# A change to a kernel

A Trainium2 kernel in raw Bass. Each change is traced through the code before it is run; then its result is given, and at the end why.

## The inputs

From the reference program:

~~~python
kernel_name = 'mk_sandwich_d1_jaxref_r8_3863aa'
_drawn_inputs = setup_inputs
def setup_inputs(seed: int=0):
    np.random.seed(seed)
    _w = jnp.asarray
    def _L0_attn_setup():
        import jax, jax.numpy as jnp
        import numpy as np
        D_MODEL = 128
        N_HEADS = 16
        D_HEAD = 64
        BATCH = 4
        SEQ = 256
        NEG = -1000000000.0
        key = jax.random.key(seed)
        k1, k2, k3, k4, k5 = jax.random.split(key, 5)
        x = jax.random.normal(k1, (BATCH, SEQ, D_MODEL), dtype=jnp.float32)
        std = 0.02
        wq = jax.random.normal(k2, (N_HEADS, D_HEAD, D_MODEL), dtype=jnp.float32) * std
        wk = jax.random.normal(k3, (N_HEADS, D_HEAD, D_MODEL), dtype=jnp.float32) * std
        wv = jax.random.normal(k4, (N_HEADS, D_HEAD, D_MODEL), dtype=jnp.float32) * std
        wo = jax.random.normal(k5, (D_MODEL, N_HEADS * D_HEAD), dtype=jnp.float32) * std
        return {'x': x, 'wq': wq, 'wk': wk, 'wv': wv, 'wo': wo}
    _L0_attn_in = _L0_attn_setup()
    def _L0_ffn_setup():
        import jax, jax.numpy as jnp
        import numpy as np
        DIM = 128
        HIDDEN = 384
        SCALE = 1.0 / 127.0
        def _dequant(w_int, dtype):
            return w_int.astype(dtype) * jnp.asarray(SCALE, dtype)
        key = jax.random.key(seed)
        k_x, k_g, k_u, k_d = jax.random.split(key, 4)
        x = jax.random.normal(k_x, (4, 256, DIM), dtype=jnp.float32)
        w_gate = jax.random.randint(k_g, (HIDDEN, DIM), -127, 128, dtype=jnp.int32)
        w_up = jax.random.randint(k_u, (HIDDEN, DIM), -127, 128, dtype=jnp.int32)
        w_down = jax.random.randint(k_d, (DIM, HIDDEN), -127, 128, dtype=jnp.int32)
        return {'x': x, 'w_gate': w_gate, 'w_up': w_up, 'w_down': w_down}
    _L0_ffn_in = _L0_ffn_setup()
    _d = {'L0_attn_x': _L0_attn_in['x'], 'L0_attn_wq': _L0_attn_in['wq'], 'L0_attn_wk': _L0_attn_in['wk'], 'L0_attn_wv': _L0_attn_in['wv'], 'L0_attn_wo': _L0_attn_in['wo'], 'L0_ffn_w_gate': _L0_ffn_in['w_gate'], 'L0_ffn_w_up': _L0_ffn_in['w_up'], 'L0_ffn_w_down': _L0_ffn_in['w_down']}
    _x0 = _d['L0_attn_x']
    _d['L0_attn_x'] = jax.random.normal(jax.random.fold_in(jax.random.key(seed), 1), (4, 1024, 128), dtype=_x0.dtype)
    del _x0
    return _d
def setup_inputs(seed=0):
    import zlib
    import numpy as np
    out = dict(_drawn_inputs(seed))
    spreads = {}
    factors = {}
    for name, (base, spread) in spreads.items():
        noise = np.random.default_rng([zlib.crc32(name.encode()), seed]).standard_normal(out[name].shape)
        drawn = base * np.exp(spread * noise) if base else spread * noise
        out[name] = jnp.asarray(drawn.astype(out[name].dtype))
    for name, factor in factors.items():
        out[name] = (out[name] * factor).astype(out[name].dtype)
    return out
~~~

## The kernel

This version passes the check below.

~~~python
import numpy as np
import concourse.bass as bass
import concourse.mybir as mybir
from concourse.alu_op_type import AluOpType as ALU
from contextlib import ExitStack
F32 = mybir.dt.float32
F16 = mybir.dt.float16
BF16 = mybir.dt.bfloat16
I32 = mybir.dt.int32
ACT = mybir.ActivationFunctionType
AX_X = mybir.AxisListType.X
P = 128
SEQS, SEQ, DIM = 4, 1024, 128
HEADS, HEAD = 16, 64
HID = 384
PAIRS = HEADS // 2
BLOCKS = SEQ // P
CH = 512
HB = HID // P
EPS = 1e-5
W_SCALE = 64.0
Q_EVAC = 1.0 / (W_SCALE * 8)
K_EVAC = 1.0 / W_SCALE
ATT_EPS = EPS * (W_SCALE * W_SCALE) ** 2
FFN_DIV = 127.0
def step_groups(i):
    blocks = [(h, t) for h in range(2) for t in range(i + 1)]
    return [blocks[c:c + 4] for c in range(0, len(blocks), 4)]
STEPS = 2 * BLOCKS
GROUPS = [(s, blk) for s in range(STEPS) for blk in step_groups(s % BLOCKS)]
NG = len(GROUPS)
STEP_GROUPS = [[g for g in range(NG) if GROUPS[g][0] == s] for s in range(STEPS)]
POOL_GROUPS = [g for g in range(NG) if g % 4 == 2]
LAG = 1
BODY_TASKS = [
    ("q", 0, 0), None, ("k", 0, 0), ("q", 0, 1), ("k", 0, 1), ("o", 0, 0), ("v", 0, 0), ("v", 0, 1),
    ("q", 1, 0), ("o", 0, 1), ("k", 1, 0), ("q", 1, 1), ("k", 1, 1), ("o", 1, 0), ("v", 1, 0), ("v", 1, 1),
    ("o", 1, 1),
]
TASK_NO = {t: n for n, t in enumerate([t for t in BODY_TASKS if t])}
BODY_TASK_COUNT = len(TASK_NO)
W_TASKS = 8 + 3
X_TASKS = SEQS * SEQ // CH
FIRST_TASKS = (("q", 0), ("k", 0), ("q", 1), ("k", 1), ("v", 0), ("v", 1))
PRE_TASKS = W_TASKS + X_TASKS + len(FIRST_TASKS)
STACK_DMAS = 12
FFN_TASKS = 2
def build(nc, x, wq, wk, wv, wo, wg, wu, wd, out):
    ctx = ExitStack()
    def sb(name, shape, dt):
        return ctx.enter_context(nc.sbuf_tensor(name, shape, dt))
    def pb(name, shape, dt):
        return ctx.enter_context(nc.psum_tensor(name, shape, dt))
    def sem(name):
        return ctx.enter_context(nc.semaphore(name))
    with ctx:
        x_sb = sb("x_sb", [P, SEQS * BLOCKS, DIM], F32)
        xT_hi = sb("xT_hi", [P, SEQS * SEQ], F16)
        xT_lo = sb("xT_lo", [P, SEQS * SEQ], F16)
        f_int = sb("f_int", [P, 3, HB * P], I32)
        wT_hi = sb("wT_hi", [P, 4, PAIRS * P], F16)
        wT_lo = sb("wT_lo", [P, 4, PAIRS * P], F16)
        fT = sb("fT", [P, 3, HB * P], F16)
        ident = sb("ident", [P, P], F32)
        ident_bf = sb("ident_bf", [P, P], BF16)
        causal = sb("causal", [P, P], BF16)
        zeros = sb("zeros", [P, CH], F16)
        minus_half = sb("minus_half", [P, 8], F32)
        q_hi = sb("q_hi", [P, SEQ], F16)
        q_lo = sb("q_lo", [P, SEQ], F16)
        k_hi = sb("k_hi", [P, SEQ], F16)
        k_lo = sb("k_lo", [P, SEQ], F16)
        q_st = sb("q_st", [P, 2, 2, SEQ], F16)
        kh_st = sb("kh_st", [P, 2, 2, SEQ], F16)
        kl_st = sb("kl_st", [P, 2, 2, SEQ], F16)
        v_hi = sb("v_hi", [P, 2, SEQ], F16)
        v_lo = sb("v_lo", [P, 2, SEQ], F16)
        probs = sb("probs", [P, 2, 2, SEQ], F32)
        negmax = sb("negmax", [P, 4, 2], F32)
        rowsum = sb("rowsum", [P, 4, 2], F32)
        recip = sb("recip", [P, 4, 2], F32)
        pT_hi = sb("pT_hi", [P, 4, CH], F16)
        pT_lo = sb("pT_lo", [P, 4, CH], F16)
        pT_f = sb("pT_f", [P, 2, CH], F32)
        o_n = sb("o_n", [P, BLOCKS, P], F32)
        stage = sb("stage", [P, 2, CH], F32)
        oT_hi = sb("oT_hi", [P, PAIRS * SEQ], F16)
        oT_lo = sb("oT_lo", [P, PAIRS * SEQ], F16)
        w_raw = oT_hi[:, :].bitcast(F32).rearrange("p (w r d) -> p w r d", w=4, r=PAIRS)
        f_raw = oT_lo[:, 0:2 * 3 * HB * P].bitcast(F32).rearrange("p (w c) -> p w c", w=3)
        bst = sb("bst", [P, 8, 6], F32)
        mv = sb("mv", [P, 8, 2], F32)
        veps = sb("veps", [P, 8], F32)
        rstd = sb("rstd", [P, 8], F32)
        yn = sb("yn", [P, 8, DIM], F32)
        x1 = sb("x1", [P, 8, DIM], F32)
        x1n = sb("x1n", [P, 8, DIM], F32)
        x1T_hi = sb("x1T_hi", [P, SEQ], F16)
        x1T_lo = sb("x1T_lo", [P, SEQ], F16)
        t_f = sb("t_f", [P, 2, CH], F32)
        g_f = sb("g_f", [P, 2, CH], F32)
        h_f = sb("h_f", [P, 2, CH], F32)
        h_hi = sb("h_hi", [P, 2, HB, CH], F16)
        h_lo = sb("h_lo", [P, 2, HB, CH], F16)
        scores = pb("scores", [P, 2, SEQ], F32)
        pT = pb("pT", [P, 2, CH], F32)
        o_ps = pb("o_ps", [P, CH], F32)
        misc = pb("misc", [P, CH], F32)
        dma_w = sem("dma_w")
        dma_f = sem("dma_f")
        dma_x = [sem(f"dma_x{i}") for i in range(4)]
        dma_out = sem("dma_out")
        stacked = [sem("stacked0"), sem("stacked1")]
        const_made = sem("const_made")
        const_ready = sem("const_ready")
        f_cast = sem("f_cast")
        ln_x_stats = sem("ln_x_stats")
        ln_x_aggr = sem("ln_x_aggr")
        ln_x_veps = sem("ln_x_veps")
        ln_x_rstd = sem("ln_x_rstd")
        ln_x_done = sem("ln_x_done")
        bank_filled = sem("bank_filled")
        staged = sem("staged")
        hi_split = sem("hi_split")
        split_done = sem("split_done")
        scores_ready = sem("scores_ready")
        max_ready = sem("max_ready")
        probs_ready = sem("probs_ready")
        pT_filled = sem("pT_filled")
        pT_copied = sem("pT_copied")
        lo_by_vector = sem("lo_by_vector")
        lo_by_pool = sem("lo_by_pool")
        pv_done = sem("pv_done")
        recip_ready = sem("recip_ready")
        o_ready = sem("o_ready")
        y_ready = sem("y_ready")
        st1, ag1, ve1, rs1, yn1_done, x1_done = [sem(n) for n in ("st1", "ag1", "ve1", "rs1", "yn1_done", "x1_done")]
        st2, ag2, ve2, rs2, x1n_done = [sem(n) for n in ("st2", "ag2", "ve2", "rs2", "x1n_done")]
        st3, ag3, ve3, rs3, yn3_done, res_done = [sem(n) for n in ("st3", "ag3", "ve3", "rs3", "yn3_done", "res_done")]
        gu_ready, t_ready, g_ready, h_ready, hh_ready, hl_ready, z_ready = [sem(n) for n in (
            "gu_ready", "t_ready", "g_ready", "h_ready", "hh_ready", "hl_ready", "z_ready")]
        held = sem("held")
        RING = 4
        def task_count(n, seq, t):
            return n * BODY_TASK_COUNT + seq * FFN_TASKS + (PRE_TASKS + t + 1)
        pool_before = [len([q for q in POOL_GROUPS if q < g]) for g in range(NG + 1)]
        vec_before = [g - pool_before[g] for g in range(NG + 1)]
        def hi_count(n, seq, pools, tasks):
            return n * (len(POOL_GROUPS) + BODY_TASK_COUNT) + seq * FFN_TASKS + (PRE_HI + pools + tasks)
        PRE_HI = PRE_TASKS - 3
        def group_lo_ready(eng, n, g, before=0):
            if g < 0:
                g += NG
                if g in POOL_GROUPS:
                    eng.wait_ge(lo_by_pool, n * len(POOL_GROUPS) + (pool_before[g + 1] - len(POOL_GROUPS)) + 2)
                else:
                    eng.wait_ge(lo_by_vector, n * (NG - len(POOL_GROUPS)) + (vec_before[g + 1] - vec_before[NG]) + 2)
            elif g in POOL_GROUPS:
                eng.wait_ge(lo_by_pool, n * len(POOL_GROUPS) + pool_before[g + 1] + 2)
            else:
                eng.wait_ge(lo_by_vector, n * (NG - len(POOL_GROUPS)) + vec_before[g + 1] + 2)
        def hold(eng, semaphore, count):
            eng.wait_ge(semaphore, count)
            eng.sem_inc(held, 1)
        block = ctx.enter_context(nc.Block())
        @block.sync
        def _(sp):
            xv = x.rearrange("b (k p) d -> p (b k) d", p=P)
            for i in range(4):
                sp.dma_start(x_sb[:, i * 8:(i + 1) * 8, :], xv[:, i * 8:(i + 1) * 8, :]).then_inc(dma_x[i], 16)
                if i == 0:
                    for w, src in enumerate((wq, wk, wv)):
                        sp.dma_start(w_raw[:, w, :, :],
                                     src.rearrange("(r a) e d -> (a e) r d", a=2)).then_inc(dma_w, 16)
                    sp.dma_start(w_raw[:, 3, :, :], wo.rearrange("d (r c) -> d r c", c=P)).then_inc(dma_w, 16)
                    sp.dma_start(f_int[:, 0, :].rearrange("p (r d) -> p r d", d=DIM),
                                 wg.rearrange("(r p) d -> p r d", p=P)).then_inc(dma_f, 16)
                    sp.dma_start(f_int[:, 1, :].rearrange("p (r d) -> p r d", d=DIM),
                                 wu.rearrange("(r p) d -> p r d", p=P)).then_inc(dma_f, 16)
                    sp.dma_start(f_int[:, 2, :], wd).then_inc(dma_f, 16)
            def stack(buf, q_done, k_done):
                sp.wait_ge(split_done, q_done)
                for h in range(2):
                    rows = slice(h * HEAD, (h + 1) * HEAD)
                    sp.dma_start(q_st[0:HEAD, buf, h, :], q_hi[rows, :]).then_inc(stacked[buf], 16)
                    sp.dma_start(q_st[HEAD:P, buf, h, :], q_lo[rows, :]).then_inc(stacked[buf], 16)
                sp.wait_ge(split_done, k_done)
                for h in range(2):
                    rows = slice(h * HEAD, (h + 1) * HEAD)
                    for dst, src in ((kh_st, k_hi), (kl_st, k_lo)):
                        sp.dma_start(dst[0:HEAD, buf, h, :], src[rows, :]).then_inc(stacked[buf], 16)
                        sp.dma_start(dst[HEAD:P, buf, h, :], src[rows, :]).then_inc(stacked[buf], 16)
            stack(0, PRE_TASKS - 3, PRE_TASKS - 2)
            with sp.Fori(0, SEQS) as seq:
                with sp.Fori(0, SEQS) as j:
                    n = sp.snap(seq * 4 + j)
                    for u in range(2):
                        hold(sp, scores_ready, n * 2 * STEPS + (2 * BLOCKS * u + 1))
                        stack(1 - u, task_count(n, seq, TASK_NO[("q", u, 1)]), task_count(n, seq, TASK_NO[("k", u, 1)]))
                sp.wait_ge(res_done, seq * 2 + 2)
                sp.dma_start(out[bass.ds(seq, 1), :, :].rearrange("b (k p) d -> p (b k) d", p=P),
                             x_sb[:, bass.ds(seq * BLOCKS, BLOCKS), :]).then_inc(dma_out, 16)
            sp.wait_ge(dma_out, 16 * SEQS)
        @block.tensor
        def _(pe):
            mm = nc.tensor.matmul
            def task(count, before, fill):
                if before is not None:
                    pe.wait_ge(staged, before)
                fill().then_inc(bank_filled, 1)
            def transposes(srcs):
                def fill():
                    for c, s in enumerate(srcs):
                        last = nc.tensor.transpose(misc[:, c * P:(c + 1) * P], s, ident[:, :])
                    return last
                return fill
            def proj(kind, pair, seq, half):
                col = pair * P
                def fill():
                    if kind != "v":
                        w = "qk".index(kind)
                        rhs = (xT_hi[:, bass.ds(seq * SEQ + half * CH, CH)], xT_lo[:, bass.ds(seq * SEQ + half * CH, CH)])
                        lhs = (wT_hi[:, w, bass.ds(col, P)], wT_lo[:, w, bass.ds(col, P)])
                        mm(misc[:, :], lhs[0], rhs[0], start=True, stop=False)
                        mm(misc[:, :], lhs[0], rhs[1], start=False, stop=False)
                        return mm(misc[:, :], lhs[1], rhs[0], start=False, stop=True)
                    for c in range(4):
                        o = misc[:, c * P:(c + 1) * P]
                        tok = bass.ds(seq * SEQ + half * CH + c * P, P)
                        mm(o, xT_hi[:, tok], wT_hi[:, 2, bass.ds(col, P)], start=True, stop=False)
                        mm(o, xT_hi[:, tok], wT_lo[:, 2, bass.ds(col, P)], start=False, stop=False)
                        last = mm(o, xT_lo[:, tok], wT_hi[:, 2, bass.ds(col, P)], start=False, stop=True)
                    return last
                return fill
            def step_scores(s, h):
                buf, i = (s // BLOCKS) % 2, s % BLOCKS
                keys = (i + 1) * P
                q = q_st[:, buf, h, i * P:(i + 1) * P]
                for c0 in range(0, keys, CH):
                    c1 = min(c0 + CH, keys)
                    o = scores[:, h, c0:c1]
                    mm(o, q, kh_st[:, buf, h, c0:c1], start=True, stop=False)
                    mm(o, q, kl_st[:, buf, h, c0:c1], start=False, stop=(c1 < keys))
                mm(scores[:, h, i * P:keys], ident_bf[:, :], causal[:, :], start=False,
                   stop=True).then_inc(scores_ready, 1)
            done = 0
            pe.wait_ge(const_ready, 1)
            pe.wait_ge(dma_w, 64)
            for w in range(4):
                for half in range(2):
                    task(None, done if done else None, transposes(
                        [w_raw[:, w, half * 4 + c, :] for c in range(4)]))
                    done += 1
            pe.wait_ge(f_cast, 3)
            for f in range(3):
                task(None, done, transposes([f_raw[:, f, c * P:(c + 1) * P] for c in range(HB)]))
                done += 1
            for g in range(X_TASKS):
                pe.wait_ge(ln_x_done, g + 1)
                task(None, done, transposes([x1n[:, (g % 2) * 4 + c, :] for c in range(4)]))
                done += 1
            pe.wait_ge(split_done, W_TASKS + X_TASKS)
            for kind, half in FIRST_TASKS:
                task(None, done, proj(kind, 0, 0, half))
                done += 1
            pe.wait_ge(stacked[0], 16 * STACK_DMAS)
            step_scores(0, 0)
            step_scores(0, 1)
            pe.sem_inc(pv_done, RING)
            pe.sem_inc(lo_by_vector, 2)
            pe.sem_inc(lo_by_pool, 2)
            pe.sem_inc(pT_copied, 2)
            pe.sem_inc(o_ready, 1)
            pe.sem_inc(pT_filled, 1)
            pe.sem_inc(y_ready, 1)
            with pe.Fori(0, SEQS) as seq:
                with pe.Fori(0, SEQS) as j:
                    n = pe.snap(seq * 4 + j)
                    task_no = 0
                    def pv(g):
                        s, blocks = GROUPS[g]
                        buf, i = (s // BLOCKS) % 2, s % BLOCKS
                        group_lo_ready(pe, n, g)
                        if g == STEP_GROUPS[s][0]:
                            pe.wait_ge(o_ready, n * STEPS + (s + 1))
                        for c, (h, t) in enumerate(blocks):
                            o = o_ps[:, h * HEAD:(h + 1) * HEAD]
                            col = slice(c * P, (c + 1) * P)
                            vs = slice(t * P + h * HEAD, t * P + (h + 1) * HEAD)
                            mm(o, pT_hi[:, g % RING, col], v_hi[:, buf, vs], start=(t == 0), stop=False)
                            mm(o, pT_hi[:, g % RING, col], v_lo[:, buf, vs], start=False, stop=False)
                            last = mm(o, pT_lo[:, g % RING, col], v_hi[:, buf, vs], start=False, stop=(t == i))
                        last.then_inc(pv_done, 1)
                    for s in range(STEPS):
                        u, i = s // BLOCKS, s % BLOCKS
                        nxt = s + 1
                        if nxt % BLOCKS == 0:
                            pe.wait_ge(stacked[1 - u], n * 16 * STACK_DMAS + (u + 1) * 16 * STACK_DMAS)
                        pe.wait_ge(probs_ready, n * 2 * STEPS + (2 * s + 1))
                        step_scores(nxt, 0)
                        t = BODY_TASKS[s]
                        if t:
                            kind, uu, half = t
                            if kind == "o":
                                pe.wait_ge(o_ready, n * STEPS + (uu * BLOCKS + half * 4 + 4 + 1))
                                fill = transposes([o_n[:, half * 4 + c, :] for c in range(4)])
                            else:
                                gp = n * 2 + (u + 1)
                                fill = proj(kind, gp % PAIRS, (gp // PAIRS) % SEQS, half)
                            task(None, task_count(n, seq, task_no - 1), fill)
                            task_no += 1
                        if i in (0, 4):
                            pe.wait_ge(split_done, task_count(n, seq, TASK_NO[("v", 0, i // 4)] if u else i // 4 - 2))
                        for g in STEP_GROUPS[s]:
                            pe.wait_ge(probs_ready, n * 2 * STEPS + (2 * s + 1 + GROUPS[g][1][-1][0]))
                            prev = g - 2
                            if (prev % NG) in POOL_GROUPS:
                                pe.wait_ge(pT_copied, n * NG + (prev + 1 + 2))
                            else:
                                group_lo_ready(pe, n, prev)
                            for c, (h, t) in enumerate(GROUPS[g][1]):
                                last = nc.tensor.transpose(pT[:, g % 2, c * P:(c + 1) * P],
                                                           probs[:, s % 2, h, t * P:(t + 1) * P], ident[:, :])
                            last.then_inc(pT_filled, 1)
                            if g >= LAG:
                                pv(g - LAG)
                            if g == STEP_GROUPS[s][0]:
                                pe.wait_ge(probs_ready, n * 2 * STEPS + (2 * s + 2))
                                step_scores(nxt, 1)
                    for g in range(NG - LAG, NG):
                        pv(g)
                    pe.wait_ge(o_ready, n * STEPS + (STEPS + 1))
                    task(None, task_count(n, seq, task_no - 1), transposes([o_n[:, 4 + c, :] for c in range(4)]))
                    task_no += 1
                    assert task_no == BODY_TASK_COUNT
                nb = pe.snap(seq * 4 + 4)
                pe.wait_ge(split_done, nb * BODY_TASK_COUNT + seq * FFN_TASKS + PRE_TASKS)
                pe.wait_ge(probs_ready, nb * 2 * STEPS + 2)
                for half in range(2):
                    for c in range(4):
                        tok = half * CH + c * P
                        o = scores[:, 0, half * CH + c * P:half * CH + (c + 1) * P]
                        for r in range(PAIRS):
                            w = slice(r * P, (r + 1) * P)
                            a = slice(r * SEQ + tok, r * SEQ + tok + P)
                            mm(o, oT_hi[:, a], wT_hi[:, 3, w], start=(r == 0), stop=False)
                            mm(o, oT_hi[:, a], wT_lo[:, 3, w], start=False, stop=False)
                            last = mm(o, oT_lo[:, a], wT_hi[:, 3, w], start=False, stop=(r == PAIRS - 1))
                    last.then_inc(y_ready, 1)
                for half in range(2):
                    pe.wait_ge(x1n_done, seq * 2 + half + 1)
                    task(None, nb * BODY_TASK_COUNT + seq * FFN_TASKS + (PRE_TASKS + half),
                         transposes([x1n[:, half * 4 + c, :] for c in range(4)]))
                for c in range(2 * HB):
                    half, hb = c // HB, c % HB
                    bank = 1 - c % 2
                    if hb == 0:
                        pe.wait_ge(split_done, nb * BODY_TASK_COUNT + seq * FFN_TASKS + (PRE_TASKS + half + 1))
                    if c >= 2:
                        pe.wait_ge(h_ready, seq * 2 * HB + c - 1)
                    elif c == 1:
                        pe.wait_ge(yn1_done, seq * 2 + 2)
                    for m in range(2):
                        o = scores[:, bank, m * CH:(m + 1) * CH]
                        w = fT[:, m, hb * P:(hb + 1) * P]
                        mm(o, w, x1T_hi[:, half * CH:(half + 1) * CH], start=True, stop=False)
                        last = mm(o, w, x1T_lo[:, half * CH:(half + 1) * CH], start=False, stop=True)
                    last.then_inc(gu_ready, 1)
                for half in range(2):
                    pe.wait_ge(hl_ready, seq * 2 * HB + (half + 1) * HB)
                    for c in range(4):
                        o = pT[:, half, c * P:(c + 1) * P]
                        col = slice(c * P, (c + 1) * P)
                        for hb in range(HB):
                            w = fT[:, 2, hb * P:(hb + 1) * P]
                            mm(o, h_hi[:, half, hb, col], w, start=(hb == 0), stop=False)
                            last = mm(o, h_lo[:, half, hb, col], w, start=False, stop=(hb == HB - 1))
                    last.then_inc(z_ready, 1)
                pe.wait_ge(yn3_done, seq * 2 + 2)
        @block.scalar
        def _(act):
            def copy_task(count_filled, slot, cols, scale, free):
                act.wait_ge(bank_filled, count_filled)
                if free is not None:
                    act.wait_ge(split_done, free)
                nc.scalar.activation(stage[:, slot, 0:cols], misc[:, 0:cols], ACT.Copy, scale=scale).then_inc(staged, 1)
            def task_copy(n, seq, t, kind):
                scale = {"q": Q_EVAC, "k": K_EVAC, "v": 1.0, "o": 1.0}[kind]
                copy_task(task_count(n, seq, t), (PRE_TASKS + t) % 2, CH, scale, task_count(n, seq, t - 2))
            def exp(n, s, first=False):
                def head(h):
                    i = s % BLOCKS
                    keys = (i + 1) * P
                    if first:
                        act.wait_ge(max_ready, h + 1)
                    else:
                        act.wait_ge(max_ready, n * 2 * STEPS + (2 * s + h + 1))
                        if h == 0:
                            act.wait_ge(pT_filled, n * NG + (STEP_GROUPS[s - 2][-1] + 1 + 1 if s >= 2 else 1))
                    nc.scalar.activation(probs[:, s % 2, h, 0:keys], scores[:, h, 0:keys], ACT.Exp,
                                         bias=negmax[:, s % 4, h:h + 1],
                                         accum_out=rowsum[:, s % 4, h:h + 1]).then_inc(probs_ready, 1)
                return head
            done = 0
            for w in range(4):
                for half in range(2):
                    copy_task(done + 1, done % 2, CH, W_SCALE, done - 1 if done >= 2 else None)
                    done += 1
            for f in range(3):
                copy_task(done + 1, done % 2, HB * P, 1.0, done - 1)
                done += 1
            for g in range(X_TASKS):
                copy_task(done + 1, done % 2, CH, 1.0, done - 1)
                done += 1
            for kind, half in FIRST_TASKS:
                scale = {"q": Q_EVAC, "k": K_EVAC, "v": 1.0}[kind]
                copy_task(done + 1, done % 2, CH, scale, done - 1)
                done += 1
            first = exp(None, 0, first=True)
            first(0)
            first(1)
            with act.Fori(0, SEQS) as seq:
                with act.Fori(0, SEQS) as j:
                    n = act.snap(seq * 4 + j)
                    task_no = 0
                    def group_copy(g):
                        cols = len(GROUPS[g][1]) * P
                        act.wait_ge(pT_filled, n * NG + (g + 1 + 1))
                        if g in POOL_GROUPS:
                            k = pool_before[g]
                            act.wait_ge(lo_by_pool, n * len(POOL_GROUPS) + (k + 1))
                            nc.scalar.copy(pT_f[:, k % 2, 0:cols], pT[:, g % 2, 0:cols]).then_inc(pT_copied, 1)
                        else:
                            act.wait_ge(pv_done, n * NG + (g + 1))
                            nc.scalar.copy(pT_hi[:, g % RING, 0:cols], pT[:, g % 2, 0:cols]).then_inc(pT_copied, 1)
                    for s in range(STEPS):
                        nxt = exp(n, s + 1)
                        gs = STEP_GROUPS[s]
                        group_copy(gs[0])
                        nxt(0)
                        for g in gs[1:3]:
                            group_copy(g)
                        nxt(1)
                        for g in gs[3:]:
                            group_copy(g)
                        if BODY_TASKS[s]:
                            task_copy(n, seq, task_no, BODY_TASKS[s][0])
                            task_no += 1
                    task_copy(n, seq, task_no, "o")
                    task_no += 1
                nb = act.snap(seq * 4 + 4)
                for half in range(2):
                    t = nb * BODY_TASK_COUNT + seq * FFN_TASKS + (PRE_TASKS + half)
                    copy_task(t + 1, (PRE_TASKS + half) % 2, CH, 1.0, t - 1)
                for c in range(2 * HB):
                    act.wait_ge(gu_ready, seq * 2 * HB + c + 1)
                    if c >= 2:
                        act.wait_ge(g_ready, seq * 2 * HB + c - 1)
                    nc.scalar.activation(t_f[:, c % 2, :], scores[:, 1 - c % 2, 0:CH], ACT.Tanh,
                                         scale=0.5 / FFN_DIV).then_inc(t_ready, 1)
        @block.vector
        def _(dve):
            tt, ts = nc.vector.tensor_tensor, nc.vector.tensor_scalar
            def row_max(n, s):
                def head(h):
                    keys = (s % BLOCKS + 1) * P
                    if n is None:
                        dve.wait_ge(scores_ready, h + 1)
                    else:
                        dve.wait_ge(scores_ready, n * 2 * STEPS + (2 * s + h + 1))
                    nc.vector.tensor_reduce(negmax[:, s % 4, h:h + 1], scores[:, h, 0:keys], AX_X, ALU.max,
                                            negate=True).then_inc(max_ready, 1)
                return head
            for g in range(X_TASKS):
                if g % 2 == 0:
                    dve.wait_ge(dma_x[g // 2], 16)
                for c in range(4):
                    last = nc.vector.bn_stats(bst[:, (g % 2) * 4 + c, :], x_sb[:, g * 4 + c, :])
                last.then_inc(ln_x_stats, 1)
                dve.wait_ge(ln_x_stats, g + 1)
                if g >= 2:
                    dve.wait_ge(ln_x_rstd, g - 1)
                for c in range(4):
                    last = nc.vector.bn_aggr(mv[:, (g % 2) * 4 + c, :], bst[:, (g % 2) * 4 + c, :])
                last.then_inc(ln_x_aggr, 1)
                dve.wait_ge(ln_x_rstd, g + 1)
                dve.wait_ge(ln_x_aggr, g + 1)
                if g >= 2:
                    dve.wait_ge(bank_filled, W_TASKS + g - 1)
                for c in range(4):
                    k = (g % 2) * 4 + c
                    last = ts(x1n[:, k, :], x_sb[:, g * 4 + c, :], mv[:, k, 0:1], rstd[:, k:k + 1],
                              ALU.subtract, ALU.mult)
                last.then_inc(ln_x_done, 1)
            row_max(None, 0)(0)
            row_max(None, 0)(1)
            with dve.Fori(0, SEQS) as seq:
                with dve.Fori(0, SEQS) as j:
                    n = dve.snap(seq * 4 + j)
                    def group_lo(g):
                        if g in POOL_GROUPS:
                            return
                        cols = len(GROUPS[g][1]) * P
                        dve.wait_ge(pT_copied, n * NG + (g + 1 + 2))
                        tt(pT_lo[:, g % RING, 0:cols], pT[:, g % 2, 0:cols], pT_hi[:, g % RING, 0:cols],
                           ALU.subtract).then_inc(lo_by_vector, 1)
                    def reciprocal(s):
                        dve.wait_ge(probs_ready, n * 2 * STEPS + (2 * s + 2))
                        nc.vector.reciprocal(recip[:, s % 4, :], rowsum[:, s % 4, :]).then_inc(recip_ready, 1)
                    def normalise(s):
                        dve.wait_ge(recip_ready, n * STEPS + (s + 1))
                        dve.wait_ge(pv_done, n * NG + (STEP_GROUPS[s][-1] + 1 + RING))
                        if s % 4 == 0:
                            u, half = s // BLOCKS, (s % BLOCKS) // 4
                            before = (0, half) if u == 1 else None
                            if before:
                                dve.wait_ge(bank_filled, task_count(n, seq, TASK_NO[("o",) + before]))
                            else:
                                dve.wait_ge(bank_filled, task_count(n, seq, -1))
                        tt(o_n[:, s % BLOCKS, :].rearrange("p (h e) -> p h e", h=2),
                           o_ps[:, 0:P].rearrange("p (h e) -> p h e", h=2),
                           recip[:, s % 4, :].unsqueeze(2).to_broadcast([P, 2, HEAD]), ALU.mult).then_inc(o_ready, 1)
                    for s in range(STEPS):
                        nxt = row_max(n, s + 1)
                        gs = STEP_GROUPS[s]
                        nxt(0)
                        if s:
                            reciprocal(s - 1)
                        group_lo(gs[0])
                        if s:
                            normalise(s - 1)
                        nxt(1)
                        for g in gs[1:]:
                            group_lo(g)
                    reciprocal(STEPS - 1)
                    normalise(STEPS - 1)
                def layernorm_stats(count, stats, aggr, k0, src, free=None):
                    for c in range(4):
                        last = nc.vector.bn_stats(bst[:, k0 + c, :], src(c))
                    last.then_inc(stats, 1)
                    hold(dve, stats, count)
                    for c in range(4):
                        last = nc.vector.bn_aggr(mv[:, k0 + c, :], bst[:, k0 + c, :])
                    last.then_inc(aggr, 1)
                def apply_norm(done, dst, k0, src):
                    for c in range(4):
                        k = k0 + c
                        last = ts(dst[:, k, :], src(c), mv[:, k, 0:1], rstd[:, k:k + 1], ALU.subtract, ALU.mult)
                    last.then_inc(done, 1)
                def y_block(half):
                    return lambda c: scores[:, 0, half * CH + c * P:half * CH + (c + 1) * P]
                for half in range(2):
                    dve.wait_ge(y_ready, seq * 2 + (half + 1 + 1))
                    layernorm_stats(seq * 2 + half + 1, st1, ag1, half * 4, y_block(half))
                for half in range(2):
                    dve.wait_ge(rs1, seq * 2 + half + 1)
                    dve.wait_ge(ag1, seq * 2 + half + 1)
                    apply_norm(yn1_done, yn, half * 4, y_block(half))
                for half in range(2):
                    dve.wait_ge(x1_done, seq * 2 + half + 1)
                    layernorm_stats(seq * 2 + half + 1, st2, ag2, half * 4, lambda c: x1[:, half * 4 + c, :])
                for half in range(2):
                    dve.wait_ge(rs2, seq * 2 + half + 1)
                    dve.wait_ge(ag2, seq * 2 + half + 1)
                    apply_norm(x1n_done, x1n, half * 4, lambda c: x1[:, half * 4 + c, :])
                for c in range(2 * HB):
                    k = seq * 2 * HB + c + 1
                    bank = 1 - c % 2
                    dve.wait_ge(t_ready, k)
                    nc.vector.scalar_tensor_tensor(out=g_f[:, c % 2, :], in0=t_f[:, c % 2, :], scalar=1.0,
                                                   in1=scores[:, bank, 0:CH], op0=ALU.add,
                                                   op1=ALU.mult).then_inc(g_ready, 1)
                    dve.wait_ge(g_ready, k)
                    if c >= 2:
                        dve.wait_ge(hl_ready, k - 2)
                    nc.vector.scalar_tensor_tensor(out=h_f[:, c % 2, :], in0=scores[:, bank, CH:2 * CH],
                                                   scalar=0.5 / (FFN_DIV * FFN_DIV), in1=g_f[:, c % 2, :],
                                                   op0=ALU.mult, op1=ALU.mult).then_inc(h_ready, 1)
                def z_block(half):
                    return lambda c: pT[:, half, c * P:(c + 1) * P]
                for half in range(2):
                    dve.wait_ge(z_ready, seq * 2 + half + 1)
                    layernorm_stats(seq * 2 + half + 1, st3, ag3, half * 4, z_block(half))
                for half in range(2):
                    dve.wait_ge(rs3, seq * 2 + half + 1)
                    dve.wait_ge(ag3, seq * 2 + half + 1)
                    apply_norm(yn3_done, yn, half * 4, z_block(half))
        @block.gpsimd
        def _(pool):
            gp = nc.gpsimd
            hi_done = [0]
            gp.memset(ident[:, :], 0.0)
            gp.memset(ident_bf[:, :], 0.0)
            gp.memset(causal[:, :], 0.0)
            gp.memset(zeros[:, :], 0.0)
            gp.memset(minus_half[:, :], -0.5).then_inc(const_made, 1)
            pool.wait_ge(const_made, 1)
            for m in (ident, ident_bf):
                gp.affine_select(out=m[:, :], in_=m[:, :], compare_op=ALU.not_equal, fill=1.0, base=0,
                                 pattern=[[-1, P]], channel_multiplier=1)
            gp.affine_select(out=causal[:, :], in_=causal[:, :], compare_op=ALU.is_ge, fill=-1e30, base=0,
                             pattern=[[-1, P]], channel_multiplier=1).then_inc(const_ready, 1)
            pool.wait_ge(dma_f, 48)
            for f in range(3):
                gp.tensor_copy(f_raw[:, f, :], f_int[:, f, :]).then_inc(f_cast, 1)
            def split(src, hi, lo, hi_count, moving=False):
                pool.sem_inc(held, 1)
                if moving:
                    gp.tensor_tensor(hi, src, zeros[:, :], ALU.add).then_inc(hi_split, 1)
                else:
                    gp.tensor_scalar(hi, src, 1.0, 0.0, ALU.mult, ALU.add).then_inc(hi_split, 1)
                pool.wait_ge(hi_split, hi_count)
                return gp.tensor_tensor(lo, src, hi, ALU.subtract)
            def make_rstd(count, aggr, veps_sem, rs_sem, k0, eps):
                hold(pool, aggr, count)
                gp.tensor_scalar(veps[:, k0:k0 + 4], mv[:, k0:k0 + 4, 1], eps, None, ALU.add).then_inc(veps_sem, 1)
                pool.wait_ge(veps_sem, count)
                gp.tensor_tensor(rstd[:, k0:k0 + 4], veps[:, k0:k0 + 4], minus_half[:, 0:4],
                                 ALU.pow).then_inc(rs_sem, 1)
            done = 0
            for w in range(4):
                for half in range(2):
                    pool.wait_ge(staged, done + 1)
                    dst = slice(half * CH, (half + 1) * CH)
                    split(stage[:, done % 2, :], wT_hi[:, w, dst], wT_lo[:, w, dst], done + 1).then_inc(split_done, 1)
                    done += 1
            hi_done = done
            for f in range(3):
                pool.wait_ge(staged, done + 1)
                gp.tensor_scalar(fT[:, f, :], stage[:, done % 2, 0:HB * P], 1.0, 0.0, ALU.mult,
                                 ALU.add).then_inc(split_done, 1)
                done += 1
            for g in range(X_TASKS + 1):
                if g < X_TASKS:
                    make_rstd(g + 1, ln_x_aggr, ln_x_veps, ln_x_rstd, (g % 2) * 4, EPS)
                if g >= 1:
                    pool.wait_ge(staged, done + 1)
                    dst = slice((g - 1) * CH, g * CH)
                    hi_done += 1
                    split(stage[:, done % 2, :], xT_hi[:, dst], xT_lo[:, dst], hi_done).then_inc(split_done, 1)
                    done += 1
            for kind, half in FIRST_TASKS:
                pool.wait_ge(staged, done + 1)
                hi, lo = {"q": (q_hi, q_lo), "k": (k_hi, k_lo), "v": (v_hi[:, 0, :], v_lo[:, 0, :])}[kind]
                dst = slice(half * CH, (half + 1) * CH)
                hi_done += 1
                split(stage[:, done % 2, :], hi[:, dst], lo[:, dst], hi_done).then_inc(split_done, 1)
                done += 1
            assert done == PRE_TASKS and hi_done == PRE_HI
            with pool.Fori(0, SEQS) as seq:
                with pool.Fori(0, SEQS) as j:
                    n = pool.snap(seq * 4 + j)
                    task_no = 0
                    pools = 0
                    def split_task(t, pools):
                        kind, uu, half = [b for b in BODY_TASKS if b][t]
                        pool.wait_ge(staged, task_count(n, seq, t))
                        src = stage[:, (PRE_TASKS + t) % 2, :]
                        if kind == "o":
                            if uu == 0:
                                pool.wait_ge(y_ready, seq * 2 + 1)
                            dst = bass.ds(j * 2 * SEQ + (uu * SEQ + half * CH), CH)
                            hi, lo = oT_hi[:, dst], oT_lo[:, dst]
                        else:
                            dst = slice(half * CH, (half + 1) * CH)
                            if kind == "v":
                                hi, lo = v_hi[:, 1 - uu, dst], v_lo[:, 1 - uu, dst]
                                if half == 0:
                                    pool.wait_ge(pv_done, n * NG + (NG // 2 * uu + RING))
                            else:
                                a, b = {"q": (q_hi, q_lo), "k": (k_hi, k_lo)}[kind]
                                hi, lo = a[:, dst], b[:, dst]
                                if half == 0:
                                    pool.wait_ge(stacked[uu], (n + 1) * 16 * STACK_DMAS)
                        split(src, hi, lo, hi_count(n, seq, pools, t + 1), kind == "o").then_inc(split_done, 1)
                    for s in range(STEPS):
                        for g in STEP_GROUPS[s]:
                            if g in POOL_GROUPS:
                                cols = len(GROUPS[g][1]) * P
                                pool.wait_ge(pT_copied, n * NG + (g + 1 + 2))
                                pool.wait_ge(pv_done, n * NG + (g + 1))
                                pools += 1
                                split(pT_f[:, (pools - 1) % 2, 0:cols], pT_hi[:, g % RING, 0:cols],
                                      pT_lo[:, g % RING, 0:cols],
                                      hi_count(n, seq, pools, task_no)).then_inc(lo_by_pool, 1)
                        if BODY_TASKS[s]:
                            split_task(task_no, pools)
                            task_no += 1
                    split_task(task_no, pools)
                    task_no += 1
                nb = pool.snap(seq * 4 + 4)
                for half in range(2):
                    make_rstd(seq * 2 + half + 1, ag1, ve1, rs1, half * 4, ATT_EPS)
                for half in range(2):
                    pool.wait_ge(yn1_done, seq * 2 + half + 1)
                    gp.tensor_tensor(x1[:, half * 4:half * 4 + 4, :],
                                     x_sb[:, bass.ds(seq * 8 + half * 4, 4), :],
                                     yn[:, half * 4:half * 4 + 4, :], ALU.add).then_inc(x1_done, 1)
                for half in range(2):
                    make_rstd(seq * 2 + half + 1, ag2, ve2, rs2, half * 4, EPS)
                for half in range(2):
                    pool.wait_ge(staged, nb * BODY_TASK_COUNT + seq * FFN_TASKS + (PRE_TASKS + half + 1))
                    dst = slice(half * CH, (half + 1) * CH)
                    split(stage[:, (PRE_TASKS + half) % 2, :], x1T_hi[:, dst], x1T_lo[:, dst],
                          hi_count(nb, seq, 0, half + 1)).then_inc(split_done, 1)
                for c in range(2 * HB):
                    half, hb = c // HB, c % HB
                    k = seq * 2 * HB + c + 1
                    hold(pool, h_ready, k)
                    gp.tensor_scalar(h_hi[:, half, hb, :], h_f[:, c % 2, :], 1.0, 0.0, ALU.mult,
                                     ALU.add).then_inc(hh_ready, 1)
                    pool.wait_ge(hh_ready, k)
                    gp.tensor_tensor(h_lo[:, half, hb, :], h_f[:, c % 2, :], h_hi[:, half, hb, :],
                                     ALU.subtract).then_inc(hl_ready, 1)
                for half in range(2):
                    make_rstd(seq * 2 + half + 1, ag3, ve3, rs3, half * 4, EPS * FFN_DIV * FFN_DIV)
                for half in range(2):
                    hold(pool, yn3_done, seq * 2 + half + 1)
                    gp.tensor_tensor(x_sb[:, bass.ds(seq * BLOCKS + half * 4, 4), :], x1[:, half * 4:half * 4 + 4, :],
                                     yn[:, half * 4:half * 4 + 4, :], ALU.add).then_inc(res_done, 1)
_INS = ["L0_attn_x", "L0_attn_wq", "L0_attn_wk", "L0_attn_wv", "L0_attn_wo",
        "L0_ffn_w_gate", "L0_ffn_w_up", "L0_ffn_w_down"]
def kernel(**inputs):
    import concourse.bacc as _bacc
    from concourse.bass_utils import run_bass_kernel_spmd as _run
    nc = _bacc.Bacc("TRN2", target_bir_lowering=False, num_devices=1)
    arrays, args = {}, []
    for name in _INS:
        a = np.ascontiguousarray(inputs[name])
        arrays[f"in_{name}"] = a
        args.append(nc.dram_tensor(f"in_{name}", a.shape, mybir.dt.from_np(a.dtype), kind="ExternalInput").ap())
    out = nc.dram_tensor("out_0", (SEQS, SEQ, DIM), F32, kind="ExternalOutput").ap()
    build(nc, *args, out)
    r = _run(nc, [arrays], core_ids=[0])
    return r.results[0]["out_0"]
~~~

## The check

Each version is built for the chip and then run in the instruction-level simulator with its race detector on. The run must end, and the outputs must be finite and agree with the reference within bounds. A version can fail by a data race, a semaphore race, a deadlock, NaN or inf, wrong values, a read of memory that it has not written, or a refusal by the build. The simulator fills memory that was never written with NaN and refuses most reads of bytes that still belong to an earlier tile. The race detector takes semaphore waits and drains, with what follows from them, as order. Queue order serves between TensorE's matmuls and transposes, except in the row-tile case below; on another engine it does not order a compute instruction's write after an earlier compute instruction's read, whatever the distance. It also counts as data races, when nothing orders them, two engines on one PSUM bank and 32-partition quadrant, reads included; two matmuls from different row tiles of one tiling mode into one bank and quadrant; and two Pool instructions in which different Q7 cores both read or both write the same 16 partitions, the cores being counted from each operand's start partition. A wait on an engine's compute instruction covers its earlier compute instructions. Most reads of SBUF or PSUM bytes last written under another tensor's name are refused, padding included.

## Change 1, to the kernel above

~~~diff
--- before.py
+++ after.py
@@ -30,11 +30,13 @@
 GROUPS = [(s, blk) for s in range(STEPS) for blk in step_groups(s % BLOCKS)]
 NG = len(GROUPS)
 STEP_GROUPS = [[g for g in range(NG) if GROUPS[g][0] == s] for s in range(STEPS)]
+LAST_GROUPS = [gs[-1] for gs in STEP_GROUPS]
 POOL_GROUPS = [g for g in range(NG) if g % 4 == 2]
-LAG = 1
+RING = 8
+LAG = 3
 BODY_TASKS = [
-    ("q", 0, 0), None, ("k", 0, 0), ("q", 0, 1), ("k", 0, 1), ("o", 0, 0), ("v", 0, 0), ("v", 0, 1),
-    ("q", 1, 0), ("o", 0, 1), ("k", 1, 0), ("q", 1, 1), ("k", 1, 1), ("o", 1, 0), ("v", 1, 0), ("v", 1, 1),
+    ("q", 0, 0), ("k", 0, 0), ("q", 0, 1), ("k", 0, 1), ("v", 0, 0), ("o", 0, 0), ("v", 0, 1), None,
+    ("q", 1, 0), ("k", 1, 0), ("q", 1, 1), ("o", 0, 1), ("k", 1, 1), ("o", 1, 0), ("v", 1, 0), ("v", 1, 1),
     ("o", 1, 1),
 ]
 TASK_NO = {t: n for n, t in enumerate([t for t in BODY_TASKS if t])}
@@ -79,8 +81,8 @@
         negmax = sb("negmax", [P, 4, 2], F32)
         rowsum = sb("rowsum", [P, 4, 2], F32)
         recip = sb("recip", [P, 4, 2], F32)
-        pT_hi = sb("pT_hi", [P, 4, CH], F16)
-        pT_lo = sb("pT_lo", [P, 4, CH], F16)
+        pT_hi = sb("pT_hi", [P, RING, CH], F16)
+        pT_lo = sb("pT_lo", [P, RING, CH], F16)
         pT_f = sb("pT_f", [P, 2, CH], F32)
         o_n = sb("o_n", [P, BLOCKS, P], F32)
         stage = sb("stage", [P, 2, CH], F32)
@@ -97,9 +99,9 @@
         x1n = sb("x1n", [P, 8, DIM], F32)
         x1T_hi = sb("x1T_hi", [P, SEQ], F16)
         x1T_lo = sb("x1T_lo", [P, SEQ], F16)
-        t_f = sb("t_f", [P, 2, CH], F32)
-        g_f = sb("g_f", [P, 2, CH], F32)
-        h_f = sb("h_f", [P, 2, CH], F32)
+        t_f = probs[:, 1, 0, :].rearrange("p (a c) -> p a c", a=2)
+        g_f = probs[:, 1, 1, :].rearrange("p (a c) -> p a c", a=2)
+        h_f = o_n[:, :, :].rearrange("p (a k) c -> p a (k c)", a=2)
         h_hi = sb("h_hi", [P, 2, HB, CH], F16)
         h_lo = sb("h_lo", [P, 2, HB, CH], F16)
         scores = pb("scores", [P, 2, SEQ], F32)
@@ -140,7 +142,6 @@
         gu_ready, t_ready, g_ready, h_ready, hh_ready, hl_ready, z_ready = [sem(n) for n in (
             "gu_ready", "t_ready", "g_ready", "h_ready", "hh_ready", "hl_ready", "z_ready")]
         held = sem("held")
-        RING = 4
         def task_count(n, seq, t):
             return n * BODY_TASK_COUNT + seq * FFN_TASKS + (PRE_TASKS + t + 1)
         pool_before = [len([q for q in POOL_GROUPS if q < g]) for g in range(NG + 1)]
@@ -522,18 +523,17 @@
                            recip[:, s % 4, :].unsqueeze(2).to_broadcast([P, 2, HEAD]), ALU.mult).then_inc(o_ready, 1)
                     for s in range(STEPS):
                         nxt = row_max(n, s + 1)
-                        gs = STEP_GROUPS[s]
                         nxt(0)
-                        if s:
-                            reciprocal(s - 1)
-                        group_lo(gs[0])
-                        if s:
-                            normalise(s - 1)
-                        nxt(1)
-                        for g in gs[1:]:
+                        reciprocal(s)
+                        for g in STEP_GROUPS[s]:
+                            if g >= LAG and g - LAG in LAST_GROUPS:
+                                normalise(GROUPS[g - LAG][0])
                             group_lo(g)
-                    reciprocal(STEPS - 1)
-                    normalise(STEPS - 1)
+                            if g == STEP_GROUPS[s][0]:
+                                nxt(1)
+                    for g in range(NG - LAG, NG):
+                        if g in LAST_GROUPS:
+                            normalise(GROUPS[g][0])
                 def layernorm_stats(count, stats, aggr, k0, src, free=None):
                     for c in range(4):
                         last = nc.vector.bn_stats(bst[:, k0 + c, :], src(c))
~~~

### Trace

1. The diff, in order.
 - Module level: `LAST_GROUPS` is new, `RING` moves there and goes 4 to 8, and `LAG` goes 1 to 3.
 - `BODY_TASKS` is reordered, with `None` now at index 7.
 - `pT_hi` and `pT_lo` get `RING` slots.
 - `t_f` and `g_f` become views of `probs[:, 1, 0]` and `probs[:, 1, 1]`; `h_f` becomes a view of `o_n`.
 - The local `RING` goes.
 - Vector loop: `reciprocal(s)` runs in step s, and `normalise` is placed by group, three groups late.

2. Group numbers. Steps 0..7 hold 1,1,2,2,3,3,4,4 groups, which is 20, so NG=40. Last groups are 0,1,3,5,8,11,15,19, then 20,21,23,25,28,31,35,39. NG % RING = 0, so slots continue across bodies. There are 10 pool groups, an even number, so `pT_f` parity also holds.

3. Does the ring protect its slots? PE adds `pe.sem_inc(pv_done, RING)` = 8. The copy waits `pv_done >= n*NG+(g+1)`, so for g=8, n=0 it needs 9, which is pv(0) done. For g=39 it needs 40, which is pv(31), the same slot 7. The Pool waits the same count before writing `pT_hi`. Vector writes `pT_lo` after `pT_copied`, which follows the ACT wait. `normalise` uses `+1 + RING` and the v split uses `+ RING`; both follow the constant. A slot's user eight groups later is of the same kind, since 8 % 4 = 0.

4. Can LAG 3 deadlock? In iteration g, PE waits for group g-2 to free its pT bank, transposes, then runs pv(g-3). Vector in iteration g runs normalise when g-3 is last, needing pv(g-3), which needs lo(g-3). For g=22: pv(19), normalise(7), then g=23 runs pv(20) on `o_ready >= n*16+9`. The tail runs pv(37), pv(38), pv(39), and vector's tail loop finds 39. The 16 last groups each get one normalise: sources 0..36 in the loop and 39 after it. ACT's copy of g into `pT_hi` needs pv(g-8), issued at g-5. No cycle forms.

5. Do the o tasks find `o_n` finished without a cycle?
 - ("o",0,0) at s=5 waits for o_ready 5, which is normalise(3), made at g=8 in step 4.
 - ("o",0,1) at s=11 waits for 9, which is normalise(7), at g=22 in step 10.
 - ("o",1,0) at s=13 waits for 13, which is normalise(11), at g=28 in step 12.
 - The last waits for 17 after the tail pv.

 The old index 9 for ("o",0,1) would have stalled at step 9, but it has moved. In reverse, normalise(8) at g=23 waits for `bank_filled` of o(0,0), issued at s=5. Normalise(12) at g=31, step 13, waits for o(0,1), issued at s=11. Normalise(0) and (4) wait for `task_count(n, seq, -1)`, all earlier tasks. These are met and protect the writes.

6. Other tasks. The tasks number 0..15: q,k,q,k,v,o,v,q,k,q,o,k,o,v,v,o. The tokens before index 8 use u=0 and the rest u=1, so `gp` gives 2n+1 and 2n+2 as before. k(0,1) at s=3 lets SP stack buffer 1, needed at s=7; k(1,1) at s=12 serves s=15. q(1,0) on Pool waits for stacked[1], already filled by SP. v(0,·) are tasks 4 and 6, waited for by PE at s=8 and s=12 through `TASK_NO`. For u=0, `i//4 - 2` = -2 gives the count through task 14, which is v(1,1), so only o(1,1) is left out. v(1,0) at s=14 waits for pv(19), issued at g=22. Pool's `hi_count` uses running counters in program order, so it survives the reordering. One task per step still holds: 15 in the loop and one in the tail.

7. Is the `recip` ring of 4 deep enough? reciprocal(s) overwrites the slot normalise(s-4) read, and vector queue order alone does not settle a write after a read. Worst case s=11: normalise(7) is in step 10; PE waits for its o_ready at g=23 before issuing scores(12,0), and vector's `nxt(0)` waits for those scores before reciprocal(11). For s=4: normalise(0) is at g=3, PE consumes it before pv(1) at g=4 in step 3, then scores(5,0). For s=3 in the next body: normalise(15) was awaited by the tail's `STEPS + 1`. Ordered in each case. `rowsum`: exp(s) follows `max_ready` of s, and that row_max follows reciprocal(s-4) on vector, covered by the completion wait.

8. Can reciprocal(s) in step s hang? It waits for probs_ready 2s+2, which is exp(s,1), in ACT's iteration s-1. That needs row_max(s,1), already issued in vector's iteration s-1, and copies that depend on nothing vector has yet to do. For s=0, n=0 the value 2 comes from the two prologue exps.

9. The `t_f`/`g_f` alias. At a sequence's end, exp of step 16 has filled `probs` slot 0, which the next sequence's step 0 needs; slot 1 belonged to step 15. ACT's Tanh waits for `gu_ready`, a PE completion that covers all step-15 transposes; vector's g write waits for `t_ready` behind it. Next, exp(n,1) rewrites slot 1 after max_ready 3 of that body, a vector instruction issued after every g and h read. The view shapes are [P,2,512] F32, contiguous.

10. The `h_f` alias. `o_n` is last read by PE for o(1,1), covered by gu_ready, then t_ready. Pool reads `h_f` for h_lo; PE waits for `hl_ready` through 6 before `z_ready`, and vector waits for that before the next sequence's normalise. Each view keeps its tensor's name and is written before it is read. Pool reads SBUF only, so the operand is legal.

11. PSUM. Transpose g enters bank g%2 only after lo or copy of g-2, so no reader shares it. `o_ps` is handed over by o_ready and pv_done. The z matmuls enter pT after pv(38) and pv(39), which needed both lo results. The Trainium skill's PSUM page says a start flag clears written bits over the bank; head 1's start comes after head 0's chain is finished within a step, so no partial sum is lost.

12. Space: the rings add 8192 B per partition and the views free 12288 B, so use falls.

13. Weighing: no count or order broke. The riskiest new access is the reuse of `probs` slot 1 as `t_f`/`g_f`, closed by `act.wait_ge(gu_ready, ...)` on entry and the `max_ready` wait on exit. The next is the delayed normalise, closed by PE's `o_ready` wait. The forecast is a pass.

Verdict before the run: it passes the check (chance of passing: 90 in 100).

### Result

The version passed the check.

## Why change 1 passed

A near version deadlocked:

~~~text
DeadlockException: Deadlock detected!
simulate(): machine quiescent with 6 timeline(s) still parked — deadlock:
  Core 0: ACT waits for PE, PE waits for DVE, DVE waits for ACT.
  The program has branches, so an instruction said to be still to come may never run.
  Core 0: ACT is stuck at I-2473 (EventSemaphore, just before kernel.py:436): pT_filled (Sem124) is 22 and must be >= 23. PE I-399 (Matmult, kernel.py:323) adds 1 on each pass of its loop, and PE is stuck in that loop at I-1097; 39 more instructions would add to it.
[cut]
~~~

From that version to this one:

~~~diff
--- before.py
+++ after.py
@@ -36,6 +36,6 @@
 LAG = 3
 BODY_TASKS = [
-    ("q", 0, 0), None, ("k", 0, 0), ("q", 0, 1), ("k", 0, 1), ("o", 0, 0), ("v", 0, 0), ("v", 0, 1),
-    ("q", 1, 0), ("o", 0, 1), ("k", 1, 0), ("q", 1, 1), ("k", 1, 1), ("o", 1, 0), ("v", 1, 0), ("v", 1, 1),
+    ("q", 0, 0), ("k", 0, 0), ("q", 0, 1), ("k", 0, 1), ("v", 0, 0), ("o", 0, 0), ("v", 0, 1), None,
+    ("q", 1, 0), ("k", 1, 0), ("q", 1, 1), ("o", 0, 1), ("k", 1, 1), ("o", 1, 0), ("v", 1, 0), ("v", 1, 1),
     ("o", 1, 1),
 ]
~~~

The riskiest place is where PE waits for finished `o_n` blocks inside its own loop. With `LAG` at 3, step 7's last group, 19, gets `pv(19)` only when PE reaches g=22, in step 10. `normalise(7)` needs that pv and is what brings `o_ready` to 9. The ("o",0,1) task waits for exactly 9 in n=0, since `uu * BLOCKS + half * 4 + 4 + 1` = 9. The new `BODY_TASKS` puts that task at index 11, after step 10, so the wait can be met.

The near version differs only in `BODY_TASKS`, where this task sits at index 9. PE handles a step's task before its groups, so it stops in step 9 with groups 0 to 20 transposed. `pT_filled` is then 1 from the prologue plus 21, which is 22. ACT needs 21+1+1 = 23 to copy group 21, as the message says. DVE likely waits for that copy in `group_lo(21)`, and so never reaches `normalise(7)`: ACT waits for PE, PE for DVE, DVE for ACT. The message names the three engines but not PE's semaphore.

The deciding rule comes from the code: an in-order queue must issue the pv that an `o_ready` count depends on before it waits for that count.

The trace in hindsight. The forecast was right. Step 5 decided it: it placed `normalise(7)` at g=22 in step 10, found ("o",0,1) at s=11, and said that the old index 9 "would have stalled at step 9", which the near version's run bears out.

Step 6 is false in one place: "`i//4 - 2` = -2 gives the count through task 14, which is v(1,1), so only o(1,1) is left out". That is the wait at i=0; at i=4 the value is -1, the count through task 15, with o(1,1) included. The conclusion on v is unaffected.

The pass settles the doubts on `recip` depth, on the `probs` and `o_n` views and on the lagged pv waits for the checker. No chip run is shown.

To carry over. When a software-pipelining lag grows, recompute for each task that waits on the lagged result the step in which the waiting engine itself issues the producer's input, and check that the task stands after that point in its queue.
